# A change to a kernel

A Trainium2 kernel in Tile for eight cores. Each change is traced through the code before it is run; then its result is given, and at the end why.

## The inputs

From the reference program:

~~~python
kernel_name = 'mk_pixart_resid_d1_seqx_r2_bda9a6'
~~~

The reference program's inputs, by name, type and shape, before any split over the cores:

~~~text
x: bfloat16 [4, 1024, 512]
cond_1024: bfloat16 [4, 512]
ctx_1024: bfloat16 [4, 1024, 512]
L0_xcond_q_mu: bfloat16 [1, 1, 512]
L0_xcond_q_logsig: bfloat16 [1, 1, 512]
L0_xcond_lnkv_g: bfloat16 [512]
L0_xcond_lnkv_b: bfloat16 [512]
L0_xcond_lnq_g: bfloat16 [512]
L0_xcond_lnq_b: bfloat16 [512]
L0_xcond_lnm_g: bfloat16 [512]
L0_xcond_lnm_b: bfloat16 [512]
L0_xcond_lnp_g: bfloat16 [512]
L0_xcond_lnp_b: bfloat16 [512]
L0_xcond_wk: bfloat16 [512, 512]
L0_xcond_bk: bfloat16 [512]
L0_xcond_wv: bfloat16 [512, 512]
L0_xcond_bv: bfloat16 [512]
L0_xcond_wq: bfloat16 [512, 512]
L0_xcond_bq: bfloat16 [512]
L0_xcond_wu: bfloat16 [512, 512]
L0_xcond_bu: bfloat16 [512]
L0_xcond_w1: bfloat16 [512, 512]
L0_xcond_b1: bfloat16 [512]
L0_xcond_w2: bfloat16 [512, 512]
L0_xcond_b2: bfloat16 [512]
L0_ffn_w_router: bfloat16 [512]
L0_ffn_W_qkv: bfloat16 [1536, 512]
L0_ffn_W_out: bfloat16 [512, 512]
L0_ffn_g1: bfloat16 [512]
L0_ffn_g2: bfloat16 [512]
L0_ffn_W1: bfloat16 [1365, 512]
L0_ffn_W2: bfloat16 [1365, 512]
L0_ffn_W3: bfloat16 [512, 1365]
~~~

## The kernel

This version passes the check below.

~~~python
import numpy as np
import ml_dtypes
from concourse import mybir, bass
from concourse.libnrt import TRN2_NUM_CORES_PER_NODE, PhysicalAddress, get_dma_mask_from_physical, logical_to_physical_core_id
from concourse.kernels.custom_comms.operand import DstId, remote_transfer
F32 = mybir.dt.float32
BF = mybir.dt.bfloat16
F16 = mybir.dt.float16
U32 = mybir.dt.uint32
A = mybir.AluOpType
AF = mybir.ActivationFunctionType
AX = mybir.AxisListType.X
NODE = TRN2_NUM_CORES_PER_NODE
LN_EPS = 1e-5
RMS_EPS = 1e-6
SC = float(np.float32(512.0 ** 0.5))
E_LOG = float(14 * np.log(2.0))
VS = float(2.0 ** 14)
EPS_A = 1e-8
NEG = -30000.0
def input_shard_spec():
    ab = ("core_a", "core_b")
    full = ("core_a", "core_b", "hbm")
    return {
        "x": (ab, "hbm", None),
        "cond_1024": (ab, None),
        "ctx_1024": (ab, None, None),
        "L0_ffn_W_qkv": (full, None),
        "L0_ffn_W_out": (full, None),
        "L0_ffn_W3": (full, None),
    }
def _tables():
    p = np.arange(128)
    cols = []
    tie = []
    for r in range(8):
        b, h = r // 2, r % 2
        t = np.zeros((128, 280), np.float32)
        t[:, 0] = 0.0 if h == 1 else NEG
        for kb in range(4):
            row = b * 1024 + h * 512 + kb * 128 + p
            t[:, 1 + 2 * kb] = row // 64
            t[:, 2 + 2 * kb] = row % 64
        t[0, 9] = 1.0
        t[:, 272:280] = p[:, None] + 128 * np.arange(8)[None, :]
        t[1, 10] = 1.0
        t[:, 16:144] = 128 * h + np.arange(128)[None, :]
        t[:, 144:272] = 128 * (1 - h) + np.arange(128)[None, :]
        cols.append(t)
        q = np.zeros((128, 5, 512), np.float32)
        for kb in range(4):
            i = kb * 128 + p
            q[:, kb, :] = np.where(np.arange(512)[None, :] < i[:, None], -1e-30, 0.0)
        q[:, 4] = -1e-30 if h == 1 else 0.0
        tie.append(q)
    return np.stack(cols), np.stack(tie)
def p2p(tc, cc, plan, after=None):
    for arm in tc.SwitchCoreId([mybir.EngineType.Pool], n=NODE):
        lg = arm.logical
        r = lg % 8
        taken = 0
        tr = []
        for src, dst, tgt, n, sem in plan(r):
            pd = logical_to_physical_core_id(lg - r + tgt, arm.node_id_4, trn_type="TRN2")
            free = get_dma_mask_from_physical(arm.pa.phys, pd) & ~taken
            mine = [e for e in range(16) if free >> e & 1][:n]
            assert len(mine) == n
            m = sum(1 << e for e in mine)
            taken |= m
            pa = PhysicalAddress.from_phys(pd)
            tr.append(remote_transfer(dst_ids=[DstId(rid=pa.rid, pnc=pa.pnc)], dma_engine_mask=m,
                                      remote_sem=sem.sem, src=src, dst=dst))
        cc.remote_dma_fused(tr)
        if after is not None and r == 0:
            after()
def kernel(tc, ins, outs):
    nc = tc.nc
    out = outs[0]
    V, S, G, PE = nc.vector, nc.scalar, nc.gpsimd, nc.tensor
    X = {k.replace("L0_xcond_", "").replace("L0_ffn_", "f_"): v for k, v in ins.items()}
    groups = [list(range(8))]
    tcols, ttie = _tables()
    tab = nc.inline_tensor(tcols, name="core_cols")
    tabt = nc.inline_tensor(ttie.astype(ml_dtypes.bfloat16), name="core_tie")
    ident = nc.inline_tensor(np.eye(128, dtype=np.float32), name="ident_f32")
    trin = nc.inline_tensor(np.where(np.arange(128)[None, :] <= np.arange(128)[:, None], 0.0, NEG).astype(ml_dtypes.bfloat16), name="tri_bf16")
    zeros = nc.inline_tensor(np.zeros((1, 7 * 2048), ml_dtypes.bfloat16), name="zeros")
    pid = nc.sync.partition_id()
    with tc.sbuf_pool(name="const", bufs=1) as cp, \
         tc.sbuf_pool(name="work", bufs=2) as wp, \
         tc.sbuf_pool(name="small", bufs=4) as sp, \
         tc.psum_pool(name="psA", bufs=5) as psA, \
         tc.psum_pool(name="psT", bufs=2) as psT, \
         tc.psum_pool(name="psD", bufs=1) as psD:
        pbm = tc.sbuf_pool(name="iterp", bufs=1, side="right")
        bp = pbm.__enter__()
        pam = tc.sbuf_pool(name="phasea", bufs=1)
        ap = pam.__enter__()
        def C(shape, dt, name):
            return cp.tile(shape, dt, name=name)
        def CA(shape, dt, name):
            return ap.tile(shape, dt, name=name)
        def CB(shape, dt, name):
            return bp.tile(shape, dt, name=name)
        def pa(name="pa"):
            return psA.tile([128, 512], F32, name=name, tag="pa")
        def row(n):
            return X[n].rearrange("(o d) -> o d", o=1)
        cur = [C]
        def bc(name, src, pool=None):
            t = (pool or cur[0])([128, 512], BF, "bc_" + name)
            nc.sync.dma_start(out=t[:], in_=src.broadcast_to([128, 512]))
            return t
        cb = CA([128, 8, 512], BF, "cb")
        wkT = ap.tile([128, 4, 512], BF, name="wkT", tag="wkT")
        wqT = CA([128, 4, 512], BF, "wqT")
        wvT = CA([128, 4, 512], BF, "wvT")
        wu = CA([128, 4, 512], BF, "wu")
        xb = C([128, 4, 512], BF, "xb")
        idf = C([128, 128], F32, "idf")
        tcl = C([128, 280], F32, "tcl")
        rows = CA([32, 128], BF, "rows")
        w1 = CB([128, 4, 512], BF, "w1")
        w2 = CB([128, 4, 512], BF, "w2")
        sq_ = CB([128, 4, 192], BF, "sq_")
        so_ = CB([128, 4, 64], BF, "so_")
        s1_ = CB([128, 4, 160], BF, "s1_")
        s2_ = CB([128, 4, 160], BF, "s2_")
        s3_ = CB([128, 10, 64], BF, "s3_")
        tlA = wp.tile([85, 2, 512], BF, name="tlA", tag="s2")
        t3in = C([64, 85], BF, "t3in")
        mask = C([128, 256], BF, "mask")
        ctxv = X["ctx_1024"].rearrange("a (k p) d -> p (a k) d", p=128)
        for q in range(4):
            nc.scalar.dma_start(out=cb[:, 2 * q:2 * q + 2, :], in_=ctxv[:, 2 * q:2 * q + 2, :])
        nc.sync.dma_start(out=idf[:], in_=ident[:, :])
        nc.sync.dma_start_transpose(out=wkT[:], in_=X["wk"][:, :])
        names = ["lnkv_g", "lnkv_b", "bk", "bv", "lnq_g", "lnm_b"]
        for i, n in enumerate(names):
            nc.sync.dma_start(out=rows[4 * i:4 * i + 4, :], in_=X[n].rearrange("(c p) -> c p", p=128))
        nc.sync.dma_start_transpose(out=wqT[:], in_=X["wq"][:, :])
        nc.sync.dma_start(out=xb[:], in_=X["x"].rearrange("a (k p) d -> p (a k) d", p=128))
        q_ls = bc("qls", X["q_logsig"].rearrange("a b d -> (a b) d"), CA)
        q_mu = bc("qmu", X["q_mu"].rearrange("a b d -> (a b) d"), CA)
        nc.sync.dma_start(out=tcl[:], in_=tab[bass.ds(pid, 1), :, :].rearrange("o p c -> p (o c)"))
        nc.sync.dma_start_transpose(out=wvT[:], in_=X["wv"][:, :])
        nc.sync.dma_start(out=wu[:], in_=X["wu"].rearrange("(c p) j -> p c j", p=128))
        bu_r = bc("bu", row("bu"), CA)
        nc.sync.dma_start_transpose(out=sq_[:], in_=X["f_W_qkv"][:, :])
        nc.sync.dma_start_transpose(out=so_[:], in_=X["f_W_out"][:, :])
        nc.sync.dma_start_transpose(out=s3_[:], in_=X["f_W3"][:, 0:1280])
        nc.sync.dma_start_transpose(out=s1_[:], in_=X["f_W1"][bass.ds(pid * 160, 160), :])
        nc.sync.dma_start_transpose(out=s2_[:], in_=X["f_W2"][bass.ds(pid * 160, 160), :])
        nc.sync.dma_start(out=w1[:], in_=X["w1"].rearrange("(c p) j -> p c j", p=128))
        nc.sync.dma_start(out=w2[:], in_=X["w2"].rearrange("(c p) j -> p c j", p=128))
        c2r = C([2, 512], BF, "c2r")
        nc.sync.dma_start(out=c2r[0:1, :], in_=row("b2"))
        nc.sync.dma_start(out=c2r[1:2, :], in_=X["cond_1024"][:, :])
        b1row = CA([2, 512], BF, "b1row")
        nc.sync.dma_start(out=b1row[:], in_=row("b1").broadcast_to([2, 512]))
        gm_r = bc("gm", row("lnm_g"))
        lg_r = bc("lnpg", row("lnp_g"))
        lb_r = bc("lnpb", row("lnp_b"))
        nc.sync.dma_start(out=tlA[:, 0, :], in_=X["f_W1"][1280:1365, :])
        nc.sync.dma_start(out=tlA[:, 1, :], in_=X["f_W2"][1280:1365, :])
        nc.sync.dma_start(out=t3in[:], in_=X["f_W3"][:, 1280:1365])
        nc.sync.dma_start(out=mask[:, 0:128], in_=trin[:, :])
        mhalf = C([128, 8], F32, "mhalf")
        V.memset(mhalf[:], -0.5)
        ones16 = C([128, 2], F16, "ones16")
        V.memset(ones16[:], 1.0)
        ones2 = C([2, 256], F16, "ones2")
        V.memset(ones2[:], 1.0)
        onesf = C([128, 128], F32, "onesf")
        V.memset(onesf[:], 1.0)
        id16 = C([128, 128], F16, "id16")
        V.tensor_copy(id16[:], idf[:])
        idb = C([128, 128], BF, "idb")
        V.tensor_copy(idb[:], idf[:])
        def pt_tile():
            return psT.tile([128, 2, 4, 128], F16, name="PT", tag="PT")
        def rstd(ve, name):
            rs = sp.tile([128, 1], F32, name="rs" + name, tag="rs")
            G.tensor_tensor(rs[:], ve, mhalf[:, 0:1], op=A.pow)
            return rs
        def bn_ln(src, name):
            st = sp.tile([128, 6], F32, name="st" + name, tag="st")
            V.bn_stats(st[:], src)
            mv = sp.tile([128, 2], F32, name="mv" + name, tag="mv")
            V.bn_aggr(mv[:], st[:])
            ve = sp.tile([128, 1], F32, name="ve" + name, tag="ve")
            V.tensor_scalar(ve[:], mv[:, 1:2], LN_EPS, None, op0=A.add)
            return mv[:, 0:1], rstd(ve[:], name)
        def after(one, first):
            tc.add_manual_dep(one.ins, first.ins.name, mybir.DependencyInfo(mybir.DependencyClass.NoSync, mybir.DependencyReason.DATA), reason="order")
        def sq_ln(src, ssum, name):
            ss = sp.tile([128, 1], F32, name="ssq" + name, tag="ssq")
            jk = wp.tile([128, 512], BF, name="jk", tag="jk")
            sq = S.activation(jk[:], src, AF.Square, scale=float(512.0 ** -0.5), accum_out=ss[:])
            nm = sp.tile([128, 2], F32, name="nm" + name, tag="nm")
            V.tensor_scalar(nm[:, 0:1], ssum, -1.0 / 512, None, op0=A.mult)
            cc_ = V.tensor_scalar(nm[:, 1:2], nm[:, 0:1], nm[:, 0:1], LN_EPS, op0=A.mult, op1=A.subtract)
            ve = sp.tile([128, 1], F32, name="ve" + name, tag="ve")
            vi = V.tensor_scalar(ve[:], ss[:], nm[:, 1:2], None, op0=A.subtract)
            return nm[:, 0:1], rstd(ve[:], name), (sq, vi)
        def transpose_to(src16, dst_ap, name, eng):
            PT = pt_tile()
            for c in range(4):
                PE.transpose(PT[:, 0, c, :], src16[:, c * 128:(c + 1) * 128], id16[:])
            if eng == "v":
                return V.tensor_copy(dst_ap, PT[:, 0])
            return S.copy(dst_ap, PT[:, 0])
        zT = [CB([128, 4, 256], F16, "zT%d" % g) for g in range(2)]
        slots = [CB([128, 512], F32, "slots%d" % kb) for kb in range(4)]
        def make_z(kb, ssum, eng):
            nm, rs, (sq, vi) = sq_ln(slots[kb][:], ssum, "z")
            z = wp.tile([128, 512], F16, name="z", tag="z")
            zi = V.tensor_scalar(z[:], slots[kb][:], nm, rs[:], op0=A.add, op1=A.mult)
            g, kl = kb // 2, kb % 2
            zc = transpose_to(z, zT[g][:, :, kl * 128:(kl + 1) * 128], "z", eng)
            return sq, vi, zi, zc
        warm = sp.tile([128, 1], F32, name="warm", tag="warm")
        S.activation(warm[:], mhalf[:, 0:1], AF.Exp)
        pcol = psD.tile([128, 32], BF, name="pcol", tag="dn")
        nr = 4 * len(names)
        PE.transpose(pcol[:, 0:nr], rows[0:nr, :], idb[0:nr, 0:nr])
        colv = C([128, 32], F32, "colv")
        V.tensor_copy(colv[:, 0:nr], pcol[:, 0:nr])
        colb = C([128, 32], BF, "colb")
        V.tensor_copy(colb[:, 0:nr], pcol[:, 0:nr])
        col = {n: colv[:, 4 * i:4 * i + 4] for i, n in enumerate(names)}
        cbf = {n: colb[:, 4 * i:4 * i + 4] for i, n in enumerate(names)}
        M16 = CA([128, 4, 512], F16, "M16")
        N16 = ap.tile([128, 4, 512], F16, name="N16", tag="wkT")
        def fold(dst, lT, r):
            for i in range(4):
                p = pa("fold")
                for c in range(4):
                    PE.matmul(p[:], lhsT=lT[:, c, i * 128:(i + 1) * 128], rhs=r[:, c, :], start=c == 0, stop=c == 3)
                S.copy(dst[:, i, :], p[:])
        xinT = CA([128, 4, 1024], F16, "xinT")
        def ctx_ln(pr):
            xp = psA.tile([128, 4, 2, 128], F16, name="xp", tag="pa")
            for i in range(2):
                nb = 2 * pr + i
                mu, rs = bn_ln(cb[:, nb, :], "c")
                xz = wp.tile([128, 512], F16, name="xz", tag="z1")
                V.tensor_scalar(xz[:], cb[:, nb, :], mu, rs[:], op0=A.subtract, op1=A.mult)
                for c in range(4):
                    PE.transpose(xp[:, c, i, :], xz[:, c * 128:(c + 1) * 128], id16[:])
            for c in range(4):
                d = xinT[:, c, pr * 256:(pr + 1) * 256].rearrange("p (i t) -> p i t", i=2)
                if c % 2:
                    V.tensor_scalar(d, xp[:, c], col["lnkv_g"][:, c:c + 1], col["lnkv_b"][:, c:c + 1], op0=A.mult, op1=A.add)
                else:
                    S.activation(d, xp[:, c], AF.Identity, scale=col["lnkv_g"][:, c:c + 1], bias=col["lnkv_b"][:, c:c + 1])
        for pr in range(2):
            ctx_ln(pr)
        fold(M16, wkT, wqT)
        for pr in range(2, 4):
            ctx_ln(pr)
        pbk = psD.tile([128, 8], F32, name="pbk", tag="dn")
        for j in range(4):
            for c in range(4):
                PE.matmul(pbk[:, j:j + 1], lhsT=wqT[:, c, j * 128:(j + 1) * 128], rhs=cbf["bk"][:, c:c + 1], start=c == 0, stop=c == 3)
        bK = C([128, 4], F32, "bK")
        V.tensor_copy(bK[:], pbk[:, 0:4])
        KT = CB([128, 4, 1024], F16, "KT")
        Vp = CB([128, 8, 512], F16, "Vp")
        def kproj(q):
            for j in range(4):
                p = pa("pj")
                for c in range(4):
                    PE.matmul(p[:], lhsT=M16[:, c, j * 128:(j + 1) * 128], rhs=xinT[:, c, q * 512:(q + 1) * 512], start=c == 0, stop=c == 3)
                V.tensor_scalar(KT[:, j, q * 512:(q + 1) * 512], p[:], bK[:, j:j + 1], col["lnq_g"][:, j:j + 1], op0=A.add, op1=A.mult)
        els = CA([128, 512], F32, "els")
        S.activation(els[:], q_ls[:], AF.Exp)
        def slot_init(kb):
            mu, rs = bn_ln(xb[:, kb, :], "x")
            t = wp.tile([128, 512], F32, name="t", tag="t")
            V.scalar_tensor_tensor(t[:], xb[:, kb, :], mu, els[:], op0=A.subtract, op1=A.mult)
            ssum = sp.tile([128, 1], F32, name="ssum", tag="ssum")
            sl = V.scalar_tensor_tensor(slots[kb][:], t[:], rs[:], q_mu[:], op0=A.mult, op1=A.add, accum_out=ssum[:])
            make_z(kb, ssum[:], "s")
        kproj(0)
        slot_init(0)
        slot_init(1)
        kproj(1)
        slot_init(2)
        fold(N16, wvT, wu)
        slot_init(3)
        SX = [[C([128, 2, 2, 2, 4], F32, "SX%d%d" % (it, q)) for q in range(2)] for it in range(3)]
        scx = C([128, 2, 4], F32, "scx")
        hrcv = C([128, 4, 256], F16, "hrcv")
        rrcv = C([128, 512], F16, "rrcv")
        drcv = C([128, 512], F16, "drcv")
        dum = C([128, 4], F16, "dum")
        V.memset(dum[:], 0.0)
        E = [CB([128, 8, 256], F16, "E%d" % g) for g in range(2)]
        z1T = [CB([128, 4, 256], F16, "z1T%d" % g) for g in range(2)]
        zlT = [CB([128, 4, 256], F16, "zlT%d" % g) for g in range(2)]
        geT = [CB([128, 4, 256], F16, "geT%d" % g) for g in range(2)]
        glT = [CB([128, 4, 256], F16, "glT%d" % g) for g in range(2)]
        b1r = C([2, 512], F16, "b1r")
        onesb = C([2, 128], BF, "onesb")
        V.memset(onesb[:], 1.0)
        t3s = C([85, 64], BF, "t3s")
        def pair(cc, src, dst, n, k):
            p2p(tc, cc, lambda r: [(src, dst, r ^ 1, n, cc.sems[k])])
            cc.wait_inc(cc.sems[k], n, acquire=[dst])
        def logits(it, g, pr, e0=None):
            L = psA.tile([128, 2, 256], F32, name="L", tag="pa")
            for i in range(2):
                nb = 2 * pr + i
                for c in range(4):
                    PE.matmul(L[:, i, :], lhsT=KT[:, c, nb * 128:(nb + 1) * 128], rhs=zT[g][:, c, :], start=c == 0, stop=c == 3)
            q, o = pr // 2, 2 * (pr % 2)
            sx = SX[it][q]
            red = V.tensor_reduce(sx[:, 0, g, 0, o:o + 2], L[:], axis=AX, op=A.max)
            order = last[0] if g == 0 and it else None
            if order and pr < 3:
                after(red, order[pr][0])
            nb_ = sp.tile([128, 2], F32, name="nbias", tag="nbias")
            V.tensor_scalar(nb_[:], sx[:, 0, g, 0, o:o + 2], -SC, E_LOG, op0=A.mult, op1=A.add)
            for i in range(2):
                ex = S.activation(E[g][:, 2 * pr + i, :], L[:, i, :], AF.Exp, bias=nb_[:, i:i + 1], scale=SC, accum_out=sx[:, 0, g, 1, o + i:o + i + 1])
                if order and pr < 3 and i == 0:
                    after(ex, order[pr][1])
                if e0 is not None and i == 0:
                    after(ex, e0)
        last = [None, None]
        def scale_e(g, q, we):
            for i in range(4):
                nb = 4 * q + i
                op = V.tensor_scalar(E[g][:, nb, :], E[g][:, nb, :], we[:, g, i:i + 1], EPS_A * VS, op0=A.mult, op1=A.add)
            return op
        def weights(it, q):
            sx = SX[it][q]
            m_all = sx[:, :, :, 0, :].rearrange("p a g n -> p (a g) n")
            s_all = sx[:, :, :, 1, :].rearrange("p a g n -> p (a g) n")
            M = sp.tile([128, 4], F32, name="M", tag="M")
            mi = V.tensor_reduce(M[:], sx[:, :, :, 0, :].rearrange("p a g n -> p n (a g)"), axis=AX, op=A.max)
            d = sp.tile([128, 4, 4], F32, name="d", tag="d")
            V.tensor_tensor(d[:], m_all, M[:].rearrange("p (o n) -> p o n", o=1).broadcast_to([128, 4, 4]), op=A.subtract)
            e = sp.tile([128, 4, 4], F32, name="e", tag="e")
            e_op = S.activation(e[:], d[:], AF.Exp, scale=SC)
            if q:
                pre = sp.tile([128, 1], F32, name="pre", tag="pre")
                S.activation(pre[:], e[:, 0, 0:1], AF.Gelu)
            es = sp.tile([128, 4, 4], F32, name="es", tag="es")
            V.scalar_tensor_tensor(es[:], e[:], 1.0 / VS, s_all, op0=A.mult, op1=A.mult)
            ss = sp.tile([128, 4], F32, name="ss", tag="ss")
            V.tensor_reduce(ss[:], es[:].rearrange("p s n -> p n s"), axis=AX, op=A.add)
            rs = sp.tile([128, 4], F32, name="rS", tag="rS")
            V.reciprocal(rs[:], ss[:])
            we = sp.tile([128, 2, 4], F32, name="we", tag="we")
            V.tensor_tensor(we[:], e[:, 0:2, :], rs[:].rearrange("p (o n) -> p o n", o=1).broadcast_to([128, 2, 4]), op=A.mult)
            return we, e_op, scale_e(0, q, we)
        def upd():
            us = [pa("u") for _ in range(4)]
            dn = psD.tile([128, 4, 2], F32, name="dn", tag="dn")
            def lh(kb, nb):
                return E[kb // 2][:, nb, kb % 2 * 128:kb % 2 * 128 + 128]
            def den(kb, nb):
                q, i = nb // 4, nb % 4
                PE.matmul(dn[:, kb, q:q + 1], lhsT=lh(kb, nb), rhs=ones16[:, 0:1], start=i == 0, stop=i == 3)
            def num(kb, nb):
                PE.matmul(us[kb][:], lhsT=lh(kb, nb), rhs=Vp[:, nb, :], start=nb == 0, stop=nb == 7)
            for kb in range(4):
                for nb in range(4):
                    num(kb, nb)
                    den(kb, nb)
            for kb in range(4):
                for nb in range(4, 8):
                    den(kb, nb)
            for kb in range(4):
                for nb in range(4, 8):
                    num(kb, nb)
            dd = sp.tile([128, 4], F32, name="dd", tag="dd")
            V.tensor_reduce(dd[:], dn[:], axis=AX, op=A.add)
            rd = sp.tile([128, 4], F32, name="rd", tag="rd")
            V.reciprocal(rd[:], dd[:])
            return us, rd
        def mlp_in(kb, u, rd, prev):
            s1 = bp.tile([128, 512], F32, name="s1", tag="s1_%d" % kb, bufs=1)
            ssum = sp.tile([128, 1], F32, name="ssum", tag="ssum")
            s1i = V.scalar_tensor_tensor(s1[:], u[:], rd[:, kb:kb + 1], slots[kb][:], op0=A.mult, op1=A.add, accum_out=ssum[:])
            nm, rs, (_, vi) = sq_ln(s1[:], ssum[:], "s1")
            tz = wp.tile([128, 512], F32, name="tz", tag="t")
            V.scalar_tensor_tensor(tz[:], s1[:], nm, gm_r[:], op0=A.add, op1=A.mult)
            z1 = wp.tile([128, 512], F16, name="z1", tag="z1")
            V.tensor_scalar(z1[:], tz[:], rs[:], None, op0=A.mult)
            zl = bp.tile([128, 512], F16, name="zl", tag="zl", bufs=2)
            zli = V.scalar_tensor_tensor(zl[:], tz[:], rs[:], z1[:], op0=A.mult, op1=A.subtract)
            if prev is not None:
                after(s1i, prev[0 if kb == 1 else 1])
                if kb == 1:
                    after(vi, prev[1])
            PT = pt_tile()
            for h_, zz in enumerate((z1, zl)):
                for c in range(4):
                    PE.transpose(PT[:, h_, c, :], zz[:, c * 128:(c + 1) * 128], id16[:])
            ks = slice(kb % 2 * 128, kb % 2 * 128 + 128)
            S.copy(z1T[kb // 2][:, :, ks], PT[:, 0])
            S.copy(zlT[kb // 2][:, :, ks], PT[:, 1])
            return s1, (vi, zli)
        def mlp_h(g):
            for fh in range(2):
                hp = psA.tile([128, 2, 256], F32, name="hp", tag="pa")
                for fi in range(2):
                    sl = slice((2 * fh + fi) * 128, (2 * fh + fi + 1) * 128)
                    PE.matmul(hp[:, fi, :], lhsT=b1r[:, sl], rhs=ones2[:], start=True, stop=False)
                    for c in range(4):
                        PE.matmul(hp[:, fi, :], lhsT=w1[:, c, sl], rhs=z1T[g][:, c, :], start=False, stop=False)
                        PE.matmul(hp[:, fi, :], lhsT=w1[:, c, sl], rhs=zlT[g][:, c, :], start=False, stop=c == 3)
                fs = slice(2 * fh, 2 * fh + 2)
                S.activation(geT[g][:, fs, :], hp[:], AF.Gelu)
                gf = bp.tile([128, 2, 256], F32, name="gf", tag="gf", bufs=2)
                S.activation(gf[:], hp[:], AF.Gelu)
                G.tensor_tensor(glT[g][:, fs, :], gf[:], geT[g][:, fs, :], op=A.subtract)
            if g:
                pre = sp.tile([128, 1], F32, name="pre", tag="pre")
                S.activation(pre[:], gf[:, 0, 0:1], AF.Exp)
        def mlp_o(it, kb, s1):
            wo = pa("wo")
            g, ks = kb // 2, slice(kb % 2 * 128, kb % 2 * 128 + 128)
            PE.matmul(wo[:], lhsT=onesb[:], rhs=c2r[:], start=True, stop=False)
            for f in range(4):
                PE.matmul(wo[:], lhsT=geT[g][:, f, ks], rhs=w2[:, f, :], start=False, stop=False)
            for f in range(4):
                PE.matmul(wo[:], lhsT=glT[g][:, f, ks], rhs=w2[:, f, :], start=False, stop=f == 3)
            s2 = wp.tile([128, 512], F32, name="s2", tag="s2")
            ssum = sp.tile([128, 1], F32, name="ssum", tag="ssum")
            V.scalar_tensor_tensor(s2[:], wo[:], 1.0, s1[:], op0=A.mult, op1=A.add, accum_out=ssum[:])
            nm, rs, (sq, vi) = sq_ln(s2[:], ssum[:], "s2")
            return s2, nm, rs, sq, vi
        def mlp_s(kb, st):
            s2, nm, rs, sq, vi = st
            t = wp.tile([128, 512], F32, name="t", tag="t")
            ti = V.scalar_tensor_tensor(t[:], s2[:], nm, lg_r[:], op0=A.add, op1=A.mult)
            ssum2 = sp.tile([128, 1], F32, name="ssum2", tag="ssum2")
            sl = V.scalar_tensor_tensor(slots[kb][:], t[:], rs[:], lb_r[:], op0=A.mult, op1=A.add, accum_out=ssum2[:])
            return ssum2, ti, sl
        def keep_warm(n):
            w = psT.tile([128, 512], F32, name="warmp", tag="PT")
            for k in range(n):
                PE.matmul(w[:], lhsT=id16[:], rhs=KT[:, 0, 0:512], start=True, stop=True)
        def soft(it, cc, base):
            for pr in range(4):
                logits(it, 0, pr)
            if it:
                keep_warm(6)
            logits(it, 1, 0)
            logits(it, 1, 1)
            pair(cc, SX[it][0][:, 0], SX[it][0][:, 1], 4, base)
            logits(it, 1, 2)
            w0, e0, op = weights(it, 0)
            logits(it, 1, 3, e0)
            pair(cc, SX[it][1][:, 0], SX[it][1][:, 1], 4, base + 1)
            keep_warm(10)
            scale_e(1, 0, w0)
            w1_, _, op = weights(it, 1)
            scale_e(1, 1, w1_)
        def update(it):
            us, rd = upd()
            s1, pv = [None] * 4, None
            for kb in range(4):
                s1[kb], pv = mlp_in(kb, us[kb], rd, pv)
                if kb == 0:
                    keep_warm(6)
            for g in range(2):
                mlp_h(g)
                k0, k1 = 2 * g, 2 * g + 1
                a0 = mlp_o(it, k0, s1[k0])
                b0, _, _ = mlp_s(k0, a0)
                a1 = mlp_o(it, k1, s1[k1])
                if it < 2:
                    sq0, vz0, z0, _ = make_z(k0, b0[:], "s")
                    after(sq0, a1[3])
                    after(z0, a1[4])
                b1, ti, sl = mlp_s(k1, a1)
                after(ti, a1[4])
                if it < 2:
                    sqz, vz, zi, zc = make_z(k1, b1[:], "s")
                    last[0] = [(sl, sqz), (vz, sqz), (zi, zc)]
        with tc.collective(replica_groups=groups, shared_outs=[t[:] for t in SX[0]], sems=2, alternate_barrier_sems=True) as cc:
            soft(0, cc, 0)
        def hilo(dst, src, name):
            h = wp.tile([2, 512], F16, name=name + "_h", tag="z")
            V.tensor_copy(h[:], src)
            l = wp.tile([2, 512], F32, name=name + "_l", tag="s2")
            V.tensor_tensor(l[:], src, h[:], op=A.subtract)
            V.tensor_scalar(l[:], l[:], tcl[0:2, 10:11], None, op0=A.mult)
            V.scalar_tensor_tensor(dst, h[:], tcl[0:2, 9:10], l[:], op0=A.mult, op1=A.add)
        bvw = CA([128, 4, 128], BF, "bvw")
        V.tensor_copy(bvw[:], cbf["bv"].rearrange("p (c o) -> p c o", o=1).broadcast_to([128, 4, 128]))
        pbv = pa("pbv")
        for c in range(4):
            PE.matmul(pbv[:], lhsT=bvw[:, c, :], rhs=wu[:, c, :], start=c == 0, stop=c == 3)
        bV = CA([128, 512], F32, "bV")
        V.tensor_tensor(bV[:], pbv[:], bu_r[:], op=A.add)
        def vproj(nb):
            p = pa("pv")
            for c in range(4):
                PE.matmul(p[:], lhsT=xinT[:, c, nb * 128:(nb + 1) * 128], rhs=N16[:, c, :], start=c == 0, stop=c == 3)
            V.tensor_tensor(Vp[:, nb, :], p[:], bV[:], op=A.add)
        for nb in range(8):
            vproj(nb)
        lb2 = CA([128, 4, 2], BF, "lb2")
        V.tensor_copy(lb2[:], cbf["lnm_b"].rearrange("p (c o) -> p c o", o=1).broadcast_to([128, 4, 2]))
        pb = pa("pb")
        for c in range(4):
            PE.matmul(pb[0:2, :], lhsT=lb2[:, c, :], rhs=w1[:, c, :], start=c == 0, stop=c == 3)
        b1s = wp.tile([2, 512], F32, name="b1s", tag="t")
        V.tensor_tensor(b1s[:], pb[0:2, :], b1row[:], op=A.add)
        hilo(b1r[:], b1s[:], "b1v")
        pam.__exit__(None, None, None)
        pgm = tc.sbuf_pool(name="gatp", bufs=1)
        gp = pgm.__enter__()
        qkvT = gp.tile([128, 4, 1536], BF, name="qkvT")
        woT = gp.tile([128, 4, 512], BF, name="woT")
        w1T = gp.tile([128, 4, 1376], BF, name="w1T")
        w2T = gp.tile([128, 4, 1376], BF, name="w2T")
        w3T = gp.tile([128, 11, 512], BF, name="w3T")
        gat = gp.tile([128, 7, 4, 512], BF, name="gat")
        cur[0] = lambda s_, d_, n_: gp.tile(s_, d_, name=n_)
        wr_r = bc("wr", row("f_w_router"))
        g1_r = bc("g1", row("f_g1"))
        g2_r = bc("g2", row("f_g2"))
        V.tensor_scalar(mask[:, 128:256], onesf[:], tcl[:, 0:1], None, op0=A.mult)
        p12 = psD.tile([128, 8, 88], BF, name="p12", tag="dn")
        for w_ in range(2):
            for c in range(4):
                PE.transpose(p12[:, 4 * w_ + c, 0:85], tlA[:, w_, c * 128:(c + 1) * 128], idb[0:85, 0:85])
        V.tensor_copy(w1T[:, :, 1280:1365], p12[:, 0:4, 0:85])
        V.tensor_copy(w2T[:, :, 1280:1365], p12[:, 4:8, 0:85])
        p3 = psD.tile([128, 64], BF, name="p3", tag="dn")
        PE.transpose(p3[0:85, :], t3in[:], idb[0:64, 0:64])
        V.tensor_copy(t3s[:], p3[0:85, :])
        nc.sync.dma_start(out=gat[:].rearrange("p a b c -> p (a b c)"), in_=zeros[:, :].broadcast_to([128, 7 * 2048]))
        update(0)
        ffw = [(qkvT[:], sq_[:]), (woT[:], so_[:]), (w3T[:, 0:10, :], s3_[:]), (w1T[:, :, 0:1280], s1_[:]), (w2T[:, :, 0:1280], s2_[:]),
               (w3T[0:85, 10:11, :], t3s[:].rearrange("p (c i) -> p c i", c=1))]
        shared = [t[:] for a in SX[1:] for t in a] + [t[:] for t in (scx, hrcv, rrcv, drcv, gat, dum, qkvT, woT, w1T, w2T, w3T)]
        with tc.collective(replica_groups=groups, shared_outs=shared, sems=13, alternate_barrier_sems=True) as cc:
            fsum = 0
            for k in (0, 1, 2, 5, 3, 4):
                fsum += cc.remote_dma_broadcast_einops(ffw[k][0], ffw[k][1], remote_sem=cc.sems[9], repeat="R p c i -> S p c (R i)")
            for it in range(1, 3):
                soft(it, cc, 2 * it - 2)
                update(it)
            pbm.__exit__(None, None, None)
            pcm = tc.sbuf_pool(name="ffnp", bufs=1, side="right")
            fp = pcm.__enter__()
            def F(shape, dt, name):
                return fp.tile(shape, dt, name=name)
            tie = F([128, 5, 512], BF, "tie")
            nc.sync.dma_start(out=tie[:], in_=tabt[bass.ds(pid, 1), :, :, :].rearrange("o p k c -> p (o k) c"))
            ob = F([128, 4, 512], BF, "ob")
            h16 = F([128, 4, 512], F16, "h16")
            rw16 = F([128, 4, 512], F16, "rw16")
            late = []
            for kb in range(4):
                x2 = gp.tile([128, 512], F32, name="x2_%d" % kb)
                ssum = sp.tile([128, 1], F32, name="ssum", tag="ssum")
                V.scalar_tensor_tensor(x2[:], slots[kb][:], 1.0, xb[:, kb, :], op0=A.mult, op1=A.add, accum_out=ssum[:])
                nm, rs, _ = sq_ln(x2[:], ssum[:], "x2")
                xl = F([128, 512], F32, "xl%d" % kb)
                V.tensor_scalar(xl[:], x2[:], nm, rs[:], op0=A.add, op1=A.mult)
                junk = wp.tile([128, 512], F32, name="junk", tag="t")
                sci = V.scalar_tensor_tensor(junk[:], xl[:], 1.0, wr_r[:], op0=A.mult, op1=A.mult, accum_out=scx[:, 0, kb:kb + 1])
                late.append((x2, xl, rs))
            pair(cc, scx[:, 0], scx[:, 1], 4, 4)
            rkh = F([128, 2, 4], F32, "rkh")
            P = F([128, 4, 256], F16, "P")
            def ranks(hh):
                pr_ = pa("prow")
                for kb in range(4):
                    dg = fp.tile([128, 128], F32, name="dg", tag="dg", bufs=4)
                    V.tensor_scalar(dg[:], idf[:], scx[:, hh, kb:kb + 1], None, op0=A.mult)
                    PE.matmul(pr_[:, kb * 128:(kb + 1) * 128], lhsT=onesf[:], rhs=dg[:], start=True, stop=True)
                for kb in range(4):
                    junk = wp.tile([128, 512], BF, name="junk2", tag="jk")
                    V.scalar_tensor_tensor(junk[:], pr_[:], scx[:, 0, kb:kb + 1], tie[:, 4 if hh else kb, :], op0=A.subtract, op1=A.is_gt, accum_out=rkh[:, hh, kb:kb + 1])
            ranks(0)
            ranks(1)
            rk = F([128, 4], F32, "rk")
            V.tensor_tensor(rk[:], rkh[:, 0, :], rkh[:, 1, :], op=A.add)
            for kb in range(4):
                V.tensor_scalar(P[:, kb, :], tcl[:, 16:272], rk[:, kb:kb + 1], None, op0=A.is_equal)
            for kb in range(4):
                x2, xl, rs = late[kb]
                r2 = sp.tile([128, 1], F32, name="r2", tag="r2")
                V.tensor_tensor(r2[:], rs[:], rs[:], op=A.mult)
                ms = sp.tile([128, 1], F32, name="ms", tag="ms")
                V.tensor_scalar(ms[:], r2[:], -LN_EPS, 1.0, op0=A.mult, op1=A.add)
                ve = sp.tile([128, 1], F32, name="ve1", tag="ve")
                V.tensor_scalar(ve[:], ms[:], RMS_EPS, None, op0=A.add)
                r1 = rstd(ve[:], "r1")
                xg = F([128, 512], F32, "xg%d" % kb)
                after(G.tensor_tensor(xg[:], xl[:], g1_r[:], op=A.mult), sci)
                S.activation(h16[:, kb, :], xg[:], AF.Copy, scale=r1[:])
                S.copy(rw16[:, kb, :], xl[:])
            for kb in range(4):
                x2, xl, rs = late[kb]
                after(G.tensor_tensor(x2[:], x2[:], xl[:], op=A.add), sci)
            hsnd = F([128, 4, 256], F16, "hsnd")
            hown = F([128, 4, 256], F16, "hown")
            for c2_ in range(2):
                ph = pa("ph")
                for ci in range(2):
                    c = 2 * c2_ + ci
                    for kb in range(4):
                        PE.matmul(ph[:, ci * 256:(ci + 1) * 256], lhsT=h16[:, kb, c * 128:(c + 1) * 128], rhs=P[:, kb, :], start=kb == 0, stop=kb == 3)
                v = ph[:].rearrange("p (c k) -> p c k", c=2)
                cs = slice(2 * c2_, 2 * c2_ + 2)
                S.copy(hsnd[:, cs, 128:256], v[:, :, 0:128])
                V.tensor_copy(hsnd[:, cs, 0:128], v[:, :, 128:256])
                S.copy(hown[:, cs, :], v)
            pair(cc, hsnd[:], hrcv[:], 16, 5)
            rsnd = F([128, 512], F16, "rsnd")
            xown = F([128, 512], F32, "xown")
            for oth in (1, 0):
                pw = pa("pw")
                for kb in range(4):
                    PE.matmul(pw[:], lhsT=P[:, kb, oth * 128:(oth + 1) * 128], rhs=rw16[:, kb, :], start=kb == 0, stop=kb == 3)
                if oth:
                    S.copy(rsnd[:], pw[:])
                else:
                    S.copy(xown[:], pw[:])
            pair(cc, rsnd[:], rrcv[:], 16, 6)
            cc.wait_inc(cc.sems[9], fsum, acquire=[t[:] for t in (qkvT, woT, w1T, w2T, w3T)])
            hT = F([128, 4, 256], F16, "hT")
            V.tensor_tensor(hT[:], hown[:], hrcv[:], op=A.add)
            QT = F([128, 4, 128], F16, "QT")
            KT2 = F([128, 4, 256], F16, "KT2")
            V2 = F([128, 2, 512], F16, "V2")
            pq = pa("pq")
            for j in range(4):
                for c in range(4):
                    PE.matmul(pq[:, j * 128:(j + 1) * 128], lhsT=qkvT[:, c, j * 128:(j + 1) * 128], rhs=hT[:, c, 0:128], start=c == 0, stop=c == 3)
            V.tensor_copy(QT[:].rearrange("p j k -> p (j k)"), pq[:])
            for j2 in range(2):
                pk = pa("pk")
                for ji in range(2):
                    j = 2 * j2 + ji
                    for c in range(4):
                        PE.matmul(pk[:, ji * 256:(ji + 1) * 256], lhsT=qkvT[:, c, 512 + j * 128:512 + (j + 1) * 128], rhs=hT[:, c, :], start=c == 0, stop=c == 3)
                S.copy(KT2[:, 2 * j2:2 * j2 + 2, :].rearrange("p j k -> p (j k)"), pk[:])
            for t_ in range(2):
                pv = pa("pv2")
                for c in range(4):
                    PE.matmul(pv[:], lhsT=hT[:, c, t_ * 128:(t_ + 1) * 128], rhs=qkvT[:, c, 1024:1536], start=c == 0, stop=c == 3)
                V.tensor_copy(V2[:, t_, :], pv[:])
            po = psD.tile([128, 512], F32, name="po", tag="dn")
            mx = F([128, 16], F32, "mx")
            nmx = F([128, 16], F32, "nmx")
            sm = F([128, 16], F32, "sm")
            aT = float(32.0 ** -0.5)
            for hp_ in range(8):
                j, o = hp_ // 2, (hp_ % 2)
                h0 = 4 * j + 2 * o
                pscs = []
                for i in range(2):
                    hh = 2 * o + i
                    psc = pa("psc")
                    PE.matmul(psc[:, 0:256], lhsT=idb[:], rhs=mask[:], start=True, stop=False)
                    PE.matmul(psc[:, 0:256], lhsT=QT[32 * hh:32 * hh + 32, j, :], rhs=KT2[32 * hh:32 * hh + 32, j, :], start=False, stop=True)
                    V.tensor_reduce(mx[:, h0 + i:h0 + i + 1], psc[:, 0:256], axis=AX, op=A.max)
                    pscs.append(psc)
                V.tensor_scalar(nmx[:, h0:h0 + 2], mx[:, h0:h0 + 2], -aT, None, op0=A.mult)
                pe_ = fp.tile([128, 2, 256], F16, name="pexp", tag="pexp", bufs=3)
                for i in range(2):
                    S.activation(pe_[:, i, :], pscs[i][:, 0:256], AF.Exp, bias=nmx[:, h0 + i:h0 + i + 1], scale=aT, accum_out=sm[:, h0 + i:h0 + i + 1])
                PT = pt_tile()
                for i in range(2):
                    for t_ in range(2):
                        PE.transpose(PT[:, 0, 2 * i + t_, :], pe_[:, i, t_ * 128:(t_ + 1) * 128], id16[:])
                pT = fp.tile([128, 4, 128], F16, name="pT", tag="pT", bufs=2)
                V.tensor_copy(pT[:], PT[:, 0])
                for i in range(2):
                    h = h0 + i
                    for t_ in range(2):
                        PE.matmul(po[:, 32 * h:32 * h + 32], lhsT=pT[:, 2 * i + t_, :], rhs=V2[:, t_, 32 * h:32 * h + 32], start=t_ == 0, stop=t_ == 1)
            xs = xown
            G.tensor_tensor(xs[:], xown[:], rrcv[:], op=A.add)
            rsm = F([128, 16], F32, "rsm")
            V.reciprocal(rsm[:], sm[:])
            o16 = fp.tile([128, 512], F16, name="o16", tag="o16")
            V.tensor_tensor(o16[:].rearrange("p (h e) -> p h e", h=16), po[:].rearrange("p (h e) -> p h e", h=16),
                            rsm[:].rearrange("p (h o) -> p h o", o=1).broadcast_to([128, 16, 32]), op=A.mult)
            oT = F([128, 4, 128], F16, "oT")
            transpose_to(o16, oT[:], "o", "v")
            px = pa("px")
            for c in range(4):
                PE.matmul(px[:], lhsT=oT[:, c, :], rhs=woT[:, c, :], start=c == 0, stop=c == 3)
            y = F([128, 512], F32, "y")
            V.tensor_tensor(y[:], px[:], xs[:], op=A.add)
            ssq = F([128, 1], F32, "ssq")
            jk = wp.tile([128, 512], BF, name="jk", tag="jk")
            S.activation(jk[:], y[:], AF.Square, accum_out=ssq[:])
            xa = F([128, 512], F32, "xa")
            S.copy(xa[:], px[:])
            ve = sp.tile([128, 1], F32, name="ve2", tag="ve")
            V.tensor_scalar(ve[:], ssq[:], 1.0 / 512, RMS_EPS, op0=A.mult, op1=A.add)
            r2 = rstd(ve[:], "rms2")
            h2 = fp.tile([128, 512], F16, name="h2", tag="o16")
            V.scalar_tensor_tensor(h2[:], y[:], r2[:], g2_r[:], op0=A.mult, op1=A.mult)
            h2T = F([128, 4, 128], F16, "h2T")
            transpose_to(h2, h2T[:], "h2", "v")
            gT = F([128, 11, 128], F16, "gT")
            for fb in range(3):
                fs = list(range(4 * fb, min(4 * fb + 4, 11)))
                pu, pv = pa("pu"), pa("pvv")
                for w_, p_ in ((w1T, pu), (w2T, pv)):
                    for k_, f in enumerate(fs):
                        n = min(128, 1365 - f * 128)
                        for c in range(4):
                            PE.matmul(p_[0:n, k_ * 128:(k_ + 1) * 128], lhsT=w_[:, c, f * 128:f * 128 + n], rhs=h2T[:, c, :], start=c == 0, stop=c == 3)
                segs = [(0, len(fs), 128)] if fb < 2 else [(0, 2, 128), (2, 3, 85)]
                for a_, b_, n in segs:
                    sl = slice(a_ * 128, b_ * 128)
                    th = wp.tile([128, 512], F32, name="th", tag="t")
                    S.activation(th[0:n, sl], pu[0:n, sl], AF.Tanh, scale=0.5)
                    t2 = wp.tile([128, 512], F32, name="t2", tag="s2")
                    V.scalar_tensor_tensor(t2[0:n, sl], th[0:n, sl], 1.0, pu[0:n, sl], op0=A.add, op1=A.mult)
                    V.tensor_tensor(gT[0:n, 4 * fb + a_:4 * fb + b_, :].rearrange("p f k -> p (f k)"), t2[0:n, sl], pv[0:n, sl], op=A.mult)
            PTs = F([128, 2, 4, 128], F16, "PTs")
            PT = pt_tile()
            for blk in range(2):
                for kb in range(4):
                    PE.transpose(PT[:, blk, kb, :], P[:, kb, blk * 128:(blk + 1) * 128], id16[:])
                S.copy(PTs[:, blk], PT[:, blk])
            p3o = pa("p3o")
            for f in range(11):
                n = min(128, 1365 - f * 128)
                PE.matmul(p3o[:], lhsT=gT[0:n, f, :], rhs=w3T[0:n, f, :], start=f == 0, stop=f == 10)
            dl = F([128, 512], F16, "dl")
            V.scalar_tensor_tensor(dl[:], p3o[:], 0.5, xa[:], op0=A.mult, op1=A.add)
            pair(cc, dl[:], drcv[:], 16, 7)
            for kb in range(4):
                pf = pa("pf")
                PE.matmul(pf[:], lhsT=PTs[:, 0, kb, :], rhs=dl[:], start=True, stop=False)
                PE.matmul(pf[:], lhsT=PTs[:, 1, kb, :], rhs=drcv[:], start=False, stop=True)
                V.tensor_tensor(ob[:, kb, :], pf[:], late[kb][0][:], op=A.add)
                sem = cc.sems[(8, 10, 11, 12)[kb]]
                p2p(tc, cc, lambda r: [(ob[:, kb], gat[:, r - 1, kb], 0, 8, sem)] if r else [(ones16[:, 0:1], dum[:, kb:kb + 1], 0, 8, sem)],
                    after=lambda: cc.wait_inc(sem, 64, acquire=[gat[:, :, kb], dum[:, kb:kb + 1]]))
        ov = out.rearrange("b (h k p) d -> p (b h) k d", h=2, k=4, p=128)
        for kb in range(4):
            nc.sync.dma_start(out=ov[:, 0, kb, :], in_=ob[:, kb])
            nc.sync.dma_start(out=ov[:, 1:8, kb, :], in_=gat[:, :, kb, :])
        pcm.__exit__(None, None, None)
        pgm.__exit__(None, None, None)
~~~

## The check

Each version is built for the chip and then run in the instruction-level simulator with its race detector on. The run must end, and the outputs must be finite and agree with the reference within bounds. A version can fail by a data race, a semaphore race, a deadlock, NaN or inf, wrong values, a read of memory that it has not written, or a refusal by the build. The simulator fills memory that was never written with NaN and refuses most reads of bytes that still belong to an earlier tile. Tile gives a tile its slot at its first write; tiles of one tag take their slots in the order in which the code first writes them, while other ready work may be reordered; a deadlock over slots is found when the kernel is built.

## Change 1, to the kernel above

~~~diff
--- before.py
+++ after.py
@@ -205,11 +205,10 @@
             return nm[:, 0:1], rstd(ve[:], name), (sq, vi)
         def transpose_to(src16, dst_ap, name, eng):
             PT = pt_tile()
-            for c in range(4):
-                PE.transpose(PT[:, 0, c, :], src16[:, c * 128:(c + 1) * 128], id16[:])
+            ts = [PE.transpose(PT[:, 0, c, :], src16[:, c * 128:(c + 1) * 128], id16[:]) for c in range(4)]
             if eng == "v":
-                return V.tensor_copy(dst_ap, PT[:, 0])
-            return S.copy(dst_ap, PT[:, 0])
+                return V.tensor_copy(dst_ap, PT[:, 0]), ts
+            return S.copy(dst_ap, PT[:, 0]), ts
         zT = [CB([128, 4, 256], F16, "zT%d" % g) for g in range(2)]
         slots = [CB([128, 512], F32, "slots%d" % kb) for kb in range(4)]
         def make_z(kb, ssum, eng):
@@ -217,8 +216,8 @@
             z = wp.tile([128, 512], F16, name="z", tag="z")
             zi = V.tensor_scalar(z[:], slots[kb][:], nm, rs[:], op0=A.add, op1=A.mult)
             g, kl = kb // 2, kb % 2
-            zc = transpose_to(z, zT[g][:, :, kl * 128:(kl + 1) * 128], "z", eng)
-            return sq, vi, zi, zc
+            zc, ts = transpose_to(z, zT[g][:, :, kl * 128:(kl + 1) * 128], "z", eng)
+            return sq, vi, zi, zc, ts[0]
         warm = sp.tile([128, 1], F32, name="warm", tag="warm")
         S.activation(warm[:], mhalf[:, 0:1], AF.Exp)
         pcol = psD.tile([128, 32], BF, name="pcol", tag="dn")
@@ -328,7 +327,7 @@
                     after(ex, order[pr][1])
                 if e0 is not None and i == 0:
                     after(ex, e0)
-        last = [None, None]
+        last = [None, None, None]
         def scale_e(g, q, we):
             for i in range(4):
                 nb = 4 * q + i
@@ -444,12 +443,13 @@
         def keep_warm(n):
             w = psT.tile([128, 512], F32, name="warmp", tag="PT")
             for k in range(n):
-                PE.matmul(w[:], lhsT=id16[:], rhs=KT[:, 0, 0:512], start=True, stop=True)
+                m = PE.matmul(w[:], lhsT=id16[:], rhs=KT[:, 0, 0:512], start=True, stop=True)
+            return m
         def soft(it, cc, base):
             for pr in range(4):
                 logits(it, 0, pr)
             if it:
-                keep_warm(6)
+                after(last[2], keep_warm(6))
             logits(it, 1, 0)
             logits(it, 1, 1)
             pair(cc, SX[it][0][:, 0], SX[it][0][:, 1], 4, base)
@@ -466,8 +466,6 @@
             s1, pv = [None] * 4, None
             for kb in range(4):
                 s1[kb], pv = mlp_in(kb, us[kb], rd, pv)
-                if kb == 0:
-                    keep_warm(6)
             for g in range(2):
                 mlp_h(g)
                 k0, k1 = 2 * g, 2 * g + 1
@@ -475,13 +473,13 @@
                 b0, _, _ = mlp_s(k0, a0)
                 a1 = mlp_o(it, k1, s1[k1])
                 if it < 2:
-                    sq0, vz0, z0, _ = make_z(k0, b0[:], "s")
+                    sq0, vz0, z0, _, _ = make_z(k0, b0[:], "s")
                     after(sq0, a1[3])
                     after(z0, a1[4])
                 b1, ti, sl = mlp_s(k1, a1)
                 after(ti, a1[4])
                 if it < 2:
-                    sqz, vz, zi, zc = make_z(k1, b1[:], "s")
+                    sqz, vz, zi, zc, last[2] = make_z(k1, b1[:], "s")
                     last[0] = [(sl, sqz), (vz, sqz), (zi, zc)]
         with tc.collective(replica_groups=groups, shared_outs=[t[:] for t in SX[0]], sems=2, alternate_barrier_sems=True) as cc:
             soft(0, cc, 0)
~~~

### Trace

1. The hunks, in order.
   - `transpose_to`: the four `PE.transpose` calls now fill a list `ts`, and the function returns a pair. The tile is `PT`, pool psT, tag "PT", bufs=2.
   - `make_z`: unpacks the pair and returns a fifth item, `ts[0]`.
   - `last` grows from two entries to three.
   - `keep_warm` returns its last matmul; its tile is `warmp`, pool psT, tag "PT".
   - `soft`: for it>0 the six warming matmuls stay, and `after(last[2], keep_warm(6))` adds a manual edge.
   - `update`: `keep_warm(6)` after `mlp_in(0)` is removed.
   - `update`: the unpackings take five values, and the second stores `ts[0]` in `last[2]`.

2. Return shapes. `transpose_to` has other callers: `transpose_to(o16, oT[:], "o", "v")` and `transpose_to(h2, h2T[:], "h2", "v")`. Both drop the result, so a tuple does no harm. `make_z` is called in `slot_init`, which drops the result, and twice in `update`, each unpacking five values. In `make_z`, `zc, ts = ...` makes `zc` the copy again, so `(zi, zc)` in `last[0]` still holds instructions. This closes.

3. Is `m` defined in `keep_warm`? The calls use n=6 and n=10, so the loop runs and `m` is the last matmul. The call with 10 drops the value. This closes.

4. Is `last[2]` set before use? `soft(0)` has it=0, skips the branch, and never reads it. `update(0)` sets it twice, for g=0 (k1=1) and g=1 (k1=3). `soft(1)` then reads the entry for kb=3. `update(1)` sets it again and `soft(2)` reads that. `update(2)` has it=2, calls no `make_z`, and nobody reads `last[2]` later. No None reaches `after`.

5. The removed `keep_warm(6)` in `update`. It wrote a scratch tile nobody reads, from `id16` and `KT`. No wait that another access needs goes with it: it took a turn of tag "PT" between the `mlp_in(0)` tile and the `mlp_in(1)` tile, and the later tiles now simply follow each other. With `PT` copied out by `S.copy` in each user, the two slots still turn over. This closes for data.

6. Direction of the added edge. The helper is `def after(one, first)` with `tc.add_manual_dep(one.ins, first.ins.name, ...)`. Existing uses fix its meaning: `after(ex, e0)` has `e0` coming from `weights`, written before `ex`, and `after(s1i, prev[...])` has `prev` from the previous kb. So `one` runs after `first`. In the new line `one` is `last[2]`, the first transpose of kb=3's z, and `first` is the last of the six warming matmuls. So transpose T0 must come after matmul W5. T0 is written in the code in `update(it-1)`, W5 in `soft(it)`: the edge makes an earlier-written instruction wait for a later-written one.

7. Does W5 depend on T0 through data? The matmuls read `id16` and `KT[:, 0, 0:512]`. `KT` is written once by `kproj`, before the loop. `w` is a PSUM tile of its own. No data path leads from `zT[1]` or T0 to W0..W5. The four `logits(it, 0, pr)` calls in between use `zT[0]`, which kb=0 and kb=1 filled. Their `order` edges make `ex` of pr=2 wait for `zc`, hence for T0, but the warming matmuls need none of the logits. By data alone the reversal would be possible.

8. Does W0 depend on T0 through slots? Both tiles carry tag "PT" in psT with bufs=2. Tag order in the code at the end of `update(0)` is:
   - PT for `make_z(0)`, `make_z(1)` (g=0);
   - PT for `make_z(2)`, called Z2;
   - PT for `make_z(3)`, called Z3, first written by T0;
   - `warmp` of `soft(1)`, called W, first written by W0.

   (`mlp_in`'s four tiles come before all of these, and `mlp_h` and `mlp_o` use none.) A tile takes its slot at its first write, and tiles of one tag are first written in the code's order. So Z3's first write, T0, comes before W's first write, W0.

9. The cycle, run by hand. W0 may not be first until Z3 has been first-written, which is T0. T0 may not issue until W5. W5 comes after W0 in the same tile's writes. So T0 → needs W5 → follows W0 → needs T0. With two slots: Z2 occupies one until its `S.copy`, and then both are free, yet the head of the tag's order is Z3, held by T0. A free slot does not help W, since W is behind Z3 in the order. The second use (`update(1)`, `soft(2)`) repeats the same circle.

10. Could another choice by the scheduler avoid it? Other ready work may be reordered, but T0 and W0 are both first writes of one tag, and that order is the part that is not free. T0 is the very first write of Z3, not a later one: `ts[0]` is element c=0 of the list, and `PT = pt_tile()` itself takes no slot. Had the edge hung on `ts[1]`, T0 could have claimed a slot first; `last[2]` takes `ts[0]`, so this does not apply. The alternating slots therefore do not break the circle.

11. Other consequences. T0 stuck means `zc` for kb=3 never runs, so `zT[1]` columns 128:256 never arrive, and `logits(1, 1, *)` with everything after it stops. PSUM sizes are unchanged: `warmp` is 512 F32, 2 KiB, and `PT` is 2·4·128 F16, 2 KiB, each one bank. Semaphore lines and `pair` counts are untouched. The PE operand types are unchanged, so no new legality question appears.

12. Weighing. Names, tuple shapes and data hold up. The one serious finding is the manual edge that turns round two first writes of tag "PT": it holds on every schedule for it=1, and a build would meet it before any value exists. The remaining doubt is whether the builder would allow W to take its slot ahead of Z3, which the stated order of first writes rules out. The forecast is a deadlock found at build time.

Verdict before the run: it deadlocks (chance of passing: 10 in 100).

### Result

The version deadlocked.

~~~text
concourse.bass_interp.DeadlockException: Deadlock detected!
Core 0, ins I-1609, InstMatmult from kernel.py::208 deadlocked waiting for instruction I-1684, InstMatmult from kernel.py::446 to start in instruction I-1609
Core 0, ins I-1610, InstMatmult from kernel.py::208 deadlocked waiting for instruction I-1609, InstMatmult from kernel.py::208 to start in instruction I-1610
Core 0, ins I-1611, InstMatmult from kernel.py::208 deadlocked waiting for instruction I-1610, InstMatmult from kernel.py::208 to start in instruction I-1611
Core 0, ins I-1613, InstTensorCopy from kernel.py::211 deadlocked waiting for instruction I-1612, InstMatmult from kernel.py::208 to complete in instruction I-1613
Core 0, ins I-1613, InstTensorCopy from kernel.py::211 deadlocked waiting for instruction I-1609, InstMatmult from kernel.py::208 to complete in instruction I-1613
Core 0, ins I-1613, InstTensorCopy from kernel.py::211 deadlocked waiting for instruction I-1610, InstMatmult from /
~~~

## Trying a fix

Steps 6 to 9 found this circle: I-1609 is T0 (line 208), I-1684 is W5 (line 446); I-1610 and I-1611 queue behind T0, and I-1613 is a copy awaiting transposes. The message is cut. The repair must write `warmp` before Z3, keeping the edge.

~~~diff
--- before.py
+++ after.py
@@ -449,6 +449,4 @@
             for pr in range(4):
                 logits(it, 0, pr)
-            if it:
-                after(last[2], keep_warm(6))
             logits(it, 1, 0)
             logits(it, 1, 1)
@@ -480,5 +478,8 @@
                 after(ti, a1[4])
                 if it < 2:
+                    wm = keep_warm(6) if g else None
                     sqz, vz, zi, zc, last[2] = make_z(k1, b1[:], "s")
+                    if g:
+                        after(last[2], wm)
                     last[0] = [(sl, sqz), (vz, sqz), (zi, zc)]
         with tc.collective(replica_groups=groups, shared_outs=[t[:] for t in SX[0]], sems=2, alternate_barrier_sems=True) as cc:
~~~

Tag "PT" now runs Z2, `warmp`, Z3, and the edge from W5 to T0 points the same way. The six matmuls read only `id16` and `KT`, so they wait for nothing behind T0. The tile has no reader and frees its slot after its last write. PSUM size and semaphore counts stay. The remaining risk is a different order of PE work exposing a second circle through the `last[0]` edges, which looks small. Chance of passing: 90 in 100.

The patched version passed the check.

The passing run confirms that the circle is gone with `warmp` written ahead of Z3 and the edge kept; the patched version was not run on a chip. The patch cures the fault. It gives up the warming's place in `soft`, after the four `logits(it, 0, pr)` calls. "The repair must write `warmp` before Z3" is too strong: a tile of another tag could also break this circle. No run tested the removal from `update` alone.

## Why change 1 failed

The deciding rule comes from the stated check: tiles of one tag are first written in the order in which the code writes them. A manual edge that makes the earlier tile's first write wait for a write of the later tile therefore closes a circle, whatever the data allow. Before the change no manual edge made a transpose wait for a warming matmul, so the order of tag "PT" stood alone. The edge's direction comes from the helper `after(one, first)` and the message.

On a chip. The build stops while the instructions are being ordered, so no program exists and nothing reaches a chip.

The trace in hindsight. The forecast was right, by the right cause. Steps 6, 8 and 9 decided it: the edge's direction, the shared tag and the circle. Step 10's aside on `ts[1]` was not run, so whether such a version would finish is not settled. Step 5 is too wide in "With `PT` copied out by `S.copy` in each user": the attention heads and the two `transpose_to(..., "v")` calls copy `PT` with `V.tensor_copy`; the forecast does not rest on it. The message settles the direction of `add_manual_dep`, which step 6 inferred from other calls. Step 12's doubt, whether `warmp` could go ahead of Z3, is settled only as far as the deadlock and the pass show: the printed part of the message does not name the closing edge, but the patched version keeps the edge, changes the order in the code, and passes.

To carry over. When a manual order edge makes an earlier-written instruction wait for a later-written one, check whether both belong to tiles of the same pool tag, the earlier one is its tile's first write, and the later one's tile is first written after it, since the tag's order then runs the other way and closes a cycle. The cycle also closes where the earlier tile's first write only depends on the held instruction, or where the later tile needs a slot that cannot be freed until the held instruction has run.
